# A change to a kernel

A Trainium2 kernel in raw Bass. Each change is traced through the code before it is run; then its result is given, and at the end why.

## The inputs

From the reference program:

~~~python
kernel_name = 'mk_gnn_resnorm_d4_gnn_r64_590b6a'
~~~

The reference program's inputs, by name, type and shape:

~~~text
x: float32 [50000, 256]
src: int32 [25000]
dst: int32 [25000]
edge_type_16: int32 [25000]
edge_type_24: int32 [25000]
edge_weight: float32 [25000]
L0_gnn_W: float32 [256, 512]
L0_gnn_gamma: float32 [256]
L0_gnn_beta: float32 [256]
L1_gnn_W1: float32 [16, 64, 4, 4]
L1_gnn_root1: float32 [256, 256]
L1_gnn_bias1: float32 [256]
L1_gnn_W2: float32 [16, 64, 4, 4]
L1_gnn_root2: float32 [256, 256]
L1_gnn_bias2: float32 [256]
L2_gnn_relation_emb: float32 [24, 256]
L2_gnn_fc_w: float32 [256, 512]
L2_gnn_fc_b: float32 [256]
L3_gnn_W1: float32 [256, 256]
L3_gnn_b1: float32 [256]
L3_gnn_W2: float32 [256, 256]
L3_gnn_b2: float32 [256]
~~~

## The kernel

This version passes the check below. Parts that the changes do not touch are left out, as marked.

~~~python
from contextlib import ExitStack
import numpy as np
import concourse.bass as bass
from concourse import mybir
F32 = mybir.dt.float32
BF16 = mybir.dt.bfloat16
F16 = mybir.dt.float16
I32 = mybir.dt.int32
ALU = mybir.AluOpType
ACT = mybir.ActivationFunctionType
AX = mybir.AxisListType
P = 128
N_NODES, D, N_EDGES = 50000, 256, 25000
TILES = -(-N_NODES // P)
ROWS = TILES * P
RING = 8
# ... lines 17 to 23 stand in the diff
R1, R2 = 16, 24
ROW = D + 2 * R2
# ... lines 26 to 38 stand in the diff
class Graph:
    def __init__(self, sb, name, shares):
        self.meta = sb(f"{name}_meta", [P, ITEMS, FIELDS], F32)
        self.keep = sb(f"{name}_keep", [P, ITEMS], F32)
        if shares:
            self.first = sb(f"{name}_first", [P, ITEMS], F32)
            self.share = sb(f"{name}_share", [P, ITEMS], F32)
        self.table = sb(f"{name}_table", [1, 4, ITEMS], I32)
        self.octet_row = sb(f"{name}_octet_row", [1, ITEMS // OCT], I32)
        self.groups = sb(f"{name}_groups", [1, 1], I32)
    def prepare(self, sb, name):
        self.buckets = {k: sb(f"{name}_{k}", [P, TILES + 1], I32 if k.startswith("int") else F32)
                        for k in ("count", "end", "base", "seed", "int", "int2")}
class Relations:
    def __init__(self, sb):
        self.place = sb("rel_place", [EP, EC], I32)
        self.source = sb("rel_source", [EP, EC], I32)
        self.index = sb("rel_index", [P, CHUNKS], I32)
        self.kind = sb("rel_kind", [1, CHUNKS], I32)
# ... lines 58 to 64 stand in the diff
    def __enter__(self):
        self.ctx.__enter__()
        return self
    def sem(self, name):
        s = self.ctx.enter_context(self.nc.semaphore(f"{self.name}_{name}"))
# ... lines 70 to 73 left out
    def sb(self, name, shape, dt):
        return self.ctx.enter_context(self.nc.sbuf_tensor(f"{self.name}_{name}", shape, dt))
# ... lines 76 to 86 left out
class Landing:
    def __init__(self, sb, name, size=CHUNK_SLOTS * D):
# ... lines 89 to 93 left out
def load_groups(eng, graph):
    return eng.value_load(graph.groups[0:1, 0:1], min_val=-(-TILES // RING), max_val=-(-MAX_ITEMS // RING))
def move_tiles(sp, graph, s, tiles, source, result, target, later=(), lead=0):
# ... lines 97 to 99 left out
    def rows_of(n, field, first_item):
        sp.load(regs[n], graph.table[0:1, field, bass.ds(first_item, RING)])
        return [sp.snap(r, min_val=0, max_val=ALL_ROWS - P) for r in regs[n]]
    def load(stream, row, slot, used=None):
        buffer, origin, loaded, done, _ = stream
# ... lines 105 to 139 left out
def gather_rows(pool, graph, s, index, gathered, source, extra=0, field=OTHER, count=N_NODES, between=None, wide=False, clear=False):
# ... lines 141 to 180 left out
def ring_sems(ph, x_done, g_done="g_done", residual=False):
# ... lines 182 to 193 left out
    def step(self, instruction):
        self.count += 1
        instruction.then_inc(self.sem, 1)
        self.eng.wait_ge(self.sem, self.count)
class Scatter:
    LISTS = 20
    def __init__(self, pool, sems, target, place, source):
        self.pool, self.sems, self.target, self.place, self.source, self.sent = pool, sems, target, place, source, 0
    def send(self, column):
        part = self.sent // self.LISTS
        if part >= 2 and self.sent % self.LISTS == 0:
            self.pool.wait_ge(self.sems[part % 2], part // 2 * self.LISTS * 16)
        self.pool.indirect_dma_start(self.target, bass.IndirectOffsetOnAxis(ap=self.place[:, column:column + 1], axis=0),
                                     self.source(column), None).then_inc(self.sems[part % 2], 16)
        self.sent += 1
    def finish(self):
        for k in range(2):
            sent = sum(n // self.LISTS % 2 == k for n in range(self.sent))
            if sent:
                self.pool.wait_ge(self.sems[k], sent * 16)
# ... lines 214 to 216 left out
        self.iota = sb("iota", [P, TILES + 1], F32)
# ... lines 218 to 220 left out
        self.ones_row = sb("ones_row", [P, TILES + 1], F32)
        self.zero_row = sb("zero_row", [P, TILES + 1], BF16)
        self.ones = sb("ones", [P, P], F32)
        self.ones_b = sb("ones_b", [P, P], BF16)
# ... lines 225 to 227 left out
        self.before = sb("before", [P, P], BF16)
# ... lines 229 to 231 left out
        made, numbered, spared = ph.sem("made"), ph.sem("numbered"), ph.sem("spared")
# ... lines 233 to 260 left out
class Tables:
# ... lines 262 to 270 left out
    def make(self, dve, c, graphs, chain):
        KEEP = self.KEEP
        for o in range(2):
            b = graphs[o].buckets
            n = TILES
            for q in range(ITEM_CHUNKS):
# ... lines 277 to 279 left out
                for what, out in (("base", self.base), ("end", self.end)):
                    chain.step(dve.scalar_tensor_tensor(self.junk[:, 0:n], c.iota[:, 0:n], self.tile_id[:, o, q:q + 1],
                                                        b[what][:, 0:n], ALU.is_equal, ALU.mult,
# ... lines 283 to 286 left out
            chain.step(dve.tensor_scalar(v[:, LOAD, :], self.tile_id[:, o, :], float(TILES - 1), float(P), ALU.min, ALU.mult))
            chain.step(dve.tensor_scalar(v[:, LAST, :], self.end[:], -1.0, 0.0, ALU.add, ALU.max))
            chain.step(dve.tensor_tensor(self.tmp[:], self.end[:], c.item_id[:], ALU.subtract))
            chain.step(dve.tensor_scalar(self.tmp[:], self.tmp[:], 1.0, None, ALU.is_equal))
# ... lines 291 to 294 left out
            chain.step(dve.tensor_scalar(self.gi[:, o:o + 1], b["end"][:, n - 1:n], float(RING - 1), None, ALU.add))
            chain.step(dve.tensor_single_scalar(graphs[o].groups[0:1, 0:1], self.gi[0:1, o:o + 1], RING.bit_length() - 1,
                                                op=ALU.logical_shift_right))
    def turn(self, nc, sp, graphs, item_rows, s_rows, s_table):
# ... lines 299 to 305 left out
        for o in range(2):
            g = graphs[o]
# ... lines 308 to 311 left out
    def number(self, dve, graphs, chain):
        for g in graphs:
            rows = g.table[:, LOAD, :].rearrange("a (o k) -> a o k", k=OCT)
            chain.step(dve.tensor_scalar(g.octet_row[:], rows[:, :, 0], float((TILES - OCT) * P), None, ALU.min))
            chain.step(dve.tensor_tensor(self.rows_on[:], rows, g.octet_row[:].unsqueeze(2).broadcast_to([1, ITEMS // OCT, OCT]),
# ... lines 317 to 339 stand in the diff
        passed_chunks = ph.sb("passed_chunks", [1, CHUNKS, R1], F32)
        chunk_kind = ph.sb("chunk_kind", [1, CHUNKS], F32)
        bucket_i = ph.sb("bucket_i", [EP, 2, EC], I32)
        local_i = ph.sb("local_i", [EP, 2, EC], I32)
        keys = ph.sb("keys", [EP, 2, WIDTH + EC], F32)
        values = going_on[:].rearrange("p r c -> p (r c)")[:, 0:2 * (WIDTH + EC)].rearrange("p (o c) -> p o c", o=2)
        junk = seen[:].rearrange("p r c -> p (r c)")[:, 0:JUNKS * (WIDTH + EC)].rearrange("p (o c) -> p o c", o=JUNKS)
# ... lines 347 to 355 stand in the diff
        s_in, s_dve, s_keys = ph.sem("in"), ph.sem("dve"), ph.sem("keys")
        s_per_row, s_before_row = ph.sem("per_row"), ph.sem("before_row")
        s_hot, s_hist, s_start = ph.sem("hot"), ph.sem("hist"), ph.sem("start")
        s_counts, s_total, s_offset, s_values = (ph.sem(n) for n in ("counts", "total", "offset", "values"))
        s_rank, s_empty = ph.sem("rank"), ph.sem("empty")
        s_int, s_split, s_placed = ph.sem("int"), ph.sem("split"), ph.sem("placed")
        s_rec, s_pads, s_nobody, s_weights = (ph.sem(n) for n in ("rec", "pads", "nobody", "weights"))
        s_tab, s_rows, s_table = ph.sem("tab"), ph.sem("rows"), ph.sem("table")
        s_out, s_rel = ([ph.pool_dma_sem(f"{n}{k}") for k in range(2)] for n in ("out", "rel"))
        tables = Tables(ph, spread)
        def flat(t):
            return t[:].rearrange("p o c -> p (o c)")
        with nc.Block() as block:
            @block.sync
            def _(sp):
                for k, column in enumerate((src, dst, kind16, kind24)):
                    sp.dma_start(raw[:, k, :], column.rearrange("(p c) -> p c", p=EP)).then_inc(s_in, 16)
# ... lines 373 to 379 stand in the diff
                loads = load_weights(nc, sp, s_weights, w, parts, a)
                sp.wait_ge(s_tab, 1)
                tables.turn(nc, sp, graphs, item_rows, s_rows, s_table)
                sp.wait_ge(s_pads, 48)
                sp.wait_ge(s_weights, loads * 16)
            @block.vector
            def _(dve):
                chain = Chain(dve, s_dve)
                dve.tensor_copy(keys[:, :, 0:WIDTH], c.iota[0:EP, :].unsqueeze(1).broadcast_to([EP, 2, WIDTH]))
                dve.wait_ge(s_in, 80)
                for o in range(2):
                    chain.step(dve.tensor_single_scalar(bucket_i[:, o, :], raw[:, o, :], 7, op=ALU.logical_shift_right))
                    dve.tensor_copy(keys[:, o, WIDTH:], bucket_i[:, o, :]).then_inc(s_keys, 1)
                    chain.step(dve.tensor_single_scalar(local_i[:, o, :], raw[:, o, :], P - 1, op=ALU.bitwise_and))
                    dve.tensor_copy(rec[o][:, :, OTHER].bitcast(I32), raw[:, 1 - o, :])
                    dve.tensor_copy(rec[o][:, :, NODE], local_i[:, o, :])
                dve.tensor_copy(rec[1][:, :, KIND], raw[:, 2, :])
                dve.tensor_copy(rec[0][:, :, KIND], raw[:, 3, :])
                dve.memset(rec[0][:, :, MESSAGE], 0.0)
                for o in range(2):
                    chain.step(dve.tensor_copy(rec[o][:, :, WEIGHT], wt[:]))
# ... lines 401 to 422 stand in the diff
                chain.step(dve.tensor_copy(message_i[:], message[:]))
                dve.tensor_copy(rec[1][:, :, MESSAGE].bitcast(I32), message_i[:])
                dve.tensor_single_scalar(message_chunk[:], message_i[:], 7, op=ALU.logical_shift_right)
                chain.step(dve.tensor_single_scalar(message_lane[:], message_i[:], P - 1, op=ALU.bitwise_and))
                dve.scalar_tensor_tensor(relations.place[:], message_lane[:], float(CHUNKS), message_chunk[:],
                                         ALU.mult, ALU.add)
# ... lines 429 to 439 stand in the diff
                    for o in range(2):
                        n = column * 2 + o
                        if n >= JUNKS:
                            dve.wait_ge(s_rank, n + 1 - JUNKS)
                        width = WIDTH + column
# ... lines 445 to 469 stand in the diff
                    b = graphs[o].buckets
                    dve.wait_ge(s_total, o + 1)
                    chain.step(dve.tensor_scalar(b["int"][:], total[o][:], float(P - 1), None, ALU.add))
                    chain.step(dve.tensor_single_scalar(b["int2"][:], b["int"][:], 7, op=ALU.logical_shift_right))
                    chain.step(dve.tensor_scalar(b["count"][:], b["int2"][:], 1.0, None, ALU.max))
                    chain.step(dve.tensor_tensor_scan(b["end"][:], c.ones_row[:], b["count"][:], 0.0, ALU.mult, ALU.add))
                    chain.step(dve.tensor_tensor(b["base"][:], b["end"][:], b["count"][:], ALU.subtract))
                    dve.tensor_scalar(b["seed"][:], b["base"][:], float(P), None, ALU.mult).then_inc(s_start, 1)
                for o in range(2):
                    dve.wait_ge(s_offset, o + 1)
                    dve.tensor_copy(values[:, o, 0:WIDTH], hist[o][0:EP, :]).then_inc(s_values, 1)
# ... lines 481 to 496 stand in the diff
                dve.wait_ge(s_table, 32)
                tables.number(dve, graphs, chain)
# ... lines 499 to 515 stand in the diff
                    pe.wait_ge(s_counts, o + 1)
                    pe.matmul(total[o][:], c.ones_b[0:EP, :], row_counts[:, o, :], start=True, stop=True).then_inc(s_total, 1)
                for o in range(2):
                    pe.matmul(hist[o][0:EP, :], c.before[0:EP, 0:EP], row_counts[:, o, :], start=True, stop=False)
                    pe.wait_ge(s_start, o + 1)
                    pe.matmul(hist[o][0:EP, :], c.ones[0:1, 0:EP], graphs[o].buckets["seed"][0:1, :], start=False, stop=True)\
                        .then_inc(s_offset, 1)
            @block.gpsimd
            def _(pool):
                for g in graphs:
                    pool.memset(g.meta[:, :, NODE:WEIGHT], -1.0)
                    pool.memset(g.meta[:, :, WEIGHT], 0.0).then_inc(s_empty, 1)
                    pool.memset(g.meta[:, :, MESSAGE].bitcast(I32), FAR)
                    pool.memset(g.meta[:, :, OTHER].bitcast(I32), FAR).then_inc(s_empty, 1)
# ... lines 530 to 543 stand in the diff
    eng.wait_ge(sem, value)
    eng.sem_inc(s["passed"], 1)
def one_hot(dve, c, graph, out, item, weight, sem):
    dve.tensor_scalar(out, c.iota[:, 0:P], graph.meta[:, bass.ds(item, 1), NODE],
                      weight, ALU.is_equal, ALU.mult).then_inc(sem, 1)
class Pair:
    def __init__(self, group, n):
# ... lines 551 to 554 left out
        self.both = slice(self.slot, self.slot + 2)
# ... lines 556 to 568 left out
def keep_busy(pe, c, spare, n):
    for _ in range(n):
        pe.matmul(spare, c.ones_b[:], c.zero_row[:], start=True, stop=True)
def run_pairs(eng, graph, steps):
    groups = load_groups(eng, graph)
    for n in range(-max(ahead for _, ahead in steps), 0):
        for step, ahead in steps:
            if n + ahead >= 0:
                step(Pair(0, n + ahead))
    with eng.Fori(0, groups) as g:
# ... lines 579 to 584 left out
        for step, ahead in steps:
# ... lines 586 to 591 left out
class Norm:
    def __init__(self, ph, name, eps, slots=RING):
# ... lines 594 to 610 left out
    def spread(self, act, pair, values):
# ... lines 612 to 622 left out
    def apply(self, act, s, pair, result, values, scale=None, done=None):
        pass_wait(act, s, self.shifted, pair.number + 1)
        for _, k in pair.each():
# ... lines 626 to 629 left out
def mean_layer(nc, c, graph, w, gamma, beta, eps, x_in, x_both, x_out, relations, edges, records, rel_source, landing):
    PAIRS_FIXED = TILES // RING * PAIRS
    with Phase(nc, "l0") as ph:
# ... lines 633 to 637 left out
        index = ph.sb("index", [P, RING, 1], I32)
# ... lines 639 to 645 left out
        s_records, s_sources = ([ph.pool_dma_sem(f"{n}{k}") for k in range(2)] for n in ("records", "sources"))
        inner, outer = Norm(ph, "inner", eps), Norm(ph, "outer", eps)
        with nc.Block() as block:
            @block.sync
            def _(sp):
                store_regs, load_regs = ([sp.alloc_register(f"l0_{n}_{k}") for k in range(RING)] for n in ("store", "load"))
                def rows_of(regs, field, first_item):
                    sp.load(regs, graph.table[0:1, field, bass.ds(first_item, RING)])
                    return [sp.snap(r, min_val=0, max_val=ALL_ROWS - P) for r in regs]
# ... lines 655 to 663 left out
                with sp.Fori(0, hops) as g:
# ... lines 665 to 674 left out
                    sp.wait_ge(s["stored"][slot], (hops * 2 + 1) * 16)
                    sp.sem_inc(s["passed"], 1)
                for slot in range(HOP):
                    sp.wait_ge(in_both[slot], (hops + 1) * 16)
# ... lines 679 to 685 stand in the diff
                    for n in range(pair * SCATTERS_LATER // PAIRS_FIXED, (pair + 1) * SCATTERS_LATER // PAIRS_FIXED):
                        if n < EC:
                            by_dst.send(n)
                        elif SOURCES_BEFORE + n - EC < EC:
                            sources.send(SOURCES_BEFORE + n - EC)
                gather_rows(pool, graph, s, index, gathered, x_in, extra=2, between=between, wide=True, clear=True)
                by_dst.finish()
                sources.finish()
                assert by_dst.sent == EC and sources.sent == EC - SOURCES_BEFORE
            @block.vector
            def _(dve):
                def make(pair):
                    for j, k in pair.each():
                        one_hot(dve, c, graph, hot[:, k, :], j, graph.meta[:, bass.ds(j, 1), WEIGHT], s["made"])
                def accumulate(pair):
                    for j, k in pair.each():
# ... lines 702 to 706 left out
                        one_hot(dve, c, graph, hot[:, (k + 2) % RING, :], j + 2, graph.meta[:, bass.ds(j + 2, 1), WEIGHT],
# ... lines 708 to 730 left out
                dve.memset(landing.slots(CHUNK_SLOTS)[:, RING:, :], 0.0).then_inc(s["rest_cleared"], 1)
# ... lines 732 to 769 left out
def count_edges_and_message(nc, c, graphs, all_node_rows, relations, records, rel_source, name, blocks, x_in, messages, landing):
    HALF = RING // 2
# ... lines 772 to 774 left out
    PAIRS_ALL = CHUNKS // 2
    graph, node_rows = graphs[1], all_node_rows[1]
    assert LOOKED <= PAIRS_ALL
    with Phase(nc, name) as ph:
        R = CHUNK_RING
        wide = ph.sb("wide", [P, 2, R1, P], F32)
        gathered, message = landing.slots(CHUNK_SLOTS), ph.sb("message", [P, R, D], F32)
# ... lines 782 to 784 left out
        total = ph.sb("total", [P, R1, ITEMS], F32)
# ... lines 786 to 795 left out
        s = {k: ph.sem(k) for k in ("made", "counted", "taken", "zeroed", "passed", "name_turned", "named", "named_out",
                                    "summed", "hot_t", "kind2", "looked", "own", "shared", "chain", "last", "meta", "indexed",
# ... lines 798 to 800 left out
        s_g = [ph.pool_dma_sem(f"g{k}") for k in range(CHUNK_SLOTS // 2)]
        with nc.Block() as block:
            @block.sync
            def _(sp):
# ... lines 805 to 808 left out
                    sp.dma_start(rows[:, 2 * pair:2 * pair + 2, :], message[:, 2 * n:2 * n + 2, :]).then_inc(s_stored[n], 16)
                def load_names(g):
                    if g >= 2:
                        sp.wait_ge(s["hot_t"], g - 1)
# ... lines 813 to 819 stand in the diff
                    sp.dma_start(all_node_rows[1 - o].rearrange("(q p) n -> p q n", p=P),
                                 names[:, o * ITEM_CHUNKS:(o + 1) * ITEM_CHUNKS, :]).then_inc(s["named_out"], 16)
                sp.wait_ge(s["named_out"], 32)
                for g in range(2):
# ... lines 824 to 829 left out
                with sp.Fori(COUNTED // 2, (groups + 1) // 2) as both:
                    for h in range(2):
                        first = sp.snap((both + 1) * 2 * RING + h * RING, min_val=0, max_val=ITEMS - RING)
# ... lines 833 to 838 left out
                for n in range(R // 2):
                    sp.wait_ge(s_stored[n], CHUNKS // R * 16)
                sp.wait_ge(s["wide"], 16)
            @block.gpsimd
            def _(pool):
# ... lines 844 to 846 left out
                for chunk in range(CHUNKS):
                    slot = chunk % CHUNK_SLOTS
                    if chunk >= CHUNK_SLOTS:
                        pool.wait_ge(s["turned"], (chunk - CHUNK_SLOTS) // 2 + 1)
# ... lines 851 to 854 left out
            def _(dve):
                def kinds(out, item, n):
                    return dve.tensor_tensor(out, graph.meta[:, bass.ds(item, n), KIND].unsqueeze(2).broadcast_to([P, n, R1]),
                                             c.iota[:, 0:R1].unsqueeze(1).broadcast_to([P, n, R1]), ALU.is_equal)
                def make(item, half):
                    quad = slice(half * HALF, (half + 1) * HALF)
                    dve.tensor_tensor(hot[:, quad, :], graph.meta[:, bass.ds(item, HALF), NODE].unsqueeze(2).broadcast_to([P, HALF, P]),
                                      c.iota[:, 0:P].unsqueeze(1).broadcast_to([P, HALF, P]), ALU.is_equal)
                    kinds(kind[:, quad, :], item, HALF).then_inc(s["made"], 1)
# ... lines 864 to 869 left out
                def look(j, h, lap):
                    dve.wait_ge(row_in[h], (lap + 1) * 16)
                    dve.sem_inc(s["passed"], 1)
                    dve.tensor_scalar(hot_t[:, h], row[:, h], c.item_id[:, 0:1], None, ALU.is_equal).then_inc(s["hot_t"], 1)
# ... lines 874 to 888 left out
                dve.wait_ge(s["meta"], 16)
# ... lines 890 to 921 left out
                dve.tensor_scalar(graph.share[:], graph.share[:], 1.0, None, ALU.max).then_inc(s["chain"], 1)
# ... lines 923 to 951 left out
            def _(pe):
                regs = [pe.alloc_register(f"kind_{name}_{k}") for k in range(R)]
                last_regs = [pe.alloc_register(f"last{k}") for k in range(RING)]
                def turn(pair):
                    n = pair % (CHUNK_SLOTS // 2)
                    pe.wait_ge(s_g[n], (pair // (CHUNK_SLOTS // 2) + 1) * 32)
# ... lines 958 to 991 left out
                pe.wait_ge(s["meta"], 16)
# ... lines 993 to 1021 left out
def message_phase(nc, c, relations, name, blocks, x_in, messages, landing):
    with Phase(nc, name) as ph:
        R = CHUNK_RING
# ... lines 1025 to 1030 left out
        s_wide, s_turned, s_xt, s_product, s_message, s_out = (
# ... lines 1032 to 1034 left out
        s_g = [ph.pool_dma_sem(f"g{k}") for k in range(CHUNK_SLOTS // 2)]
        laps = CHUNKS // R
        with nc.Block() as block:
# ... lines 1038 to 1051 left out
            def _(pool):
                limit = pool.alloc_register(f"limit_{name}")
                pool.reg_mov(limit, N_NODES - 1)
                for chunk in range(CHUNKS):
                    slot = chunk % CHUNK_SLOTS
                    if chunk >= CHUNK_SLOTS:
                        pool.wait_ge(s_turned, (chunk - CHUNK_SLOTS) // 2 + 1)
# ... lines 1059 to 1120 left out
def relation_layer(nc, c, graph, name, root, bias, eps, x_in, messages, x_out, landing, residual=None, project=None):
# ... lines 1122 to 1386 left out
class InverseRoot:
# ... lines 1388 to 1392 left out
    def guess(self, act, shift, pair):
        pair.wait(act, self.have_v)
        act.activation(self.log[:, pair.both], self.v[:, pair.both], ACT.Ln, scale=float(2 ** LN_SCALE)).then_inc(self.logged, 1)
# ... lines 1396 to 1431 left out
        for step, ahead in steps:
# ... lines 1433 to 1438 left out
def part(step, n):
    return lambda o: step(o, n)
OWN_FIRST, OWN_LAST = 0, OCT
def attention_hop(nc, c, graph, name, node_rows, w, x_in, x_out, landing, residual=None):
# ... lines 1443 to 1446 left out
    with Phase(nc, name) as ph:
# ... lines 1448 to 1513 left out
        with nc.Block() as block:
            @block.sync
            def _(sp):
# ... lines 1517 to 1541 left out
                def load_heads(octet):
# ... lines 1543 to 1546 left out
                    sp.dma_start(head[:, octet.both, :], tiles[:, :, D + R2:]).then_inc(in_head[octet.half], 16)
# ... lines 1548 to 1596 left out
            def _(pool):
# ... lines 1598 to 1611 left out
                def gather(octet):
                    for h in range(2):
                        quad = slice(h * 4, h * 4 + 4)
# ... lines 1615 to 1656 left out
            def _(dve):
# ... lines 1658 to 1673 left out
                def scores(o):
# ... lines 1675 to 1677 left out
                    dve.tensor_tensor(both[:], ps_a, gathered[:, o.both, D:D + R2], ALU.add).then_inc(s["both"], 1)
# ... lines 1679 to 1693 left out
                def add_self(o, h):
                    at = slots_of(dve, dve_regs)
# ... lines 1696 to 1749 left out
                def add_residual(o):
                    at = slots_of(dve, dve_regs)
# ... lines 1752 to 1836 left out
            def _(pe):
# ... lines 1838 to 1849 left out
                def own_rows(o, n):
                    at = slots_of(pe, own_regs)
# ... lines 1852 to 1873 left out
                def spread(o):
# ... lines 1875 to 1890 left out
                def look_up(o):
# ... lines 1892 to 1897 left out
                    at = slots_of(pe, pe_regs)
# ... lines 1899 to 1942 left out
class WeightParts:
    def __init__(self, sb):
        self.fc = sb("fc", [P, 2, 2 * D + 1], F32)
        self.rel = sb("rel", [P, 2, R2], F32)
        self.bias2 = sb("bias2", [P, D], F32)
def load_weights(nc, sp, s_weights, w, parts, a):
# ... lines 1949 to 1962 left out
    for dst, src in loads:
        sp.dma_start(dst, src).then_inc(s_weights, 16)
    with nc.allow_non_contiguous_dma(reason="256 values once"):
        sp.dma_start(parts.fc[:, :, 2 * D:], a["L2_gnn_fc_b"].rearrange("(b p o) -> p b o", p=P, o=1)).then_inc(s_weights, 16)
    return len(loads) + 1
def combine_weights(nc, c, w, parts, graph, records):
    with Phase(nc, "weights") as ph:
        ps_h = ph.ps("h", [P, 2 * D])
        ps_t = ph.ps("t", [P, 2 * D])
        s_in, s_v, s_fc = ph.sem("in"), ph.sem("v"), ph.sem("fc")
        fc, rel = parts.fc, parts.rel
# ... lines 1974 to 1980 stand in the diff
                chain = Chain(dve, s_v)
                dve.memset(w.eps[:], EPS)
                dve.memset(w.shift[:], float(np.log(2.0) * LN_SCALE / 2))
                chain.step(dve.tensor_tensor(w.l3_bias[:], w.l3_bias[:], parts.bias2[:], ALU.add))
                dve.wait_ge(s_fc, 1)
                chain.step(dve.tensor_copy(w.heads[:].rearrange("p f r -> p (f r)"), ps_h[:, 0:4 * R2]))
                chain.step(dve.tensor_copy(w.heads_bias[:], ps_t[:, 0:R2].unsqueeze(1).broadcast_to([P, OCT, R2])))
            @block.tensor
            def _(pe):
                for f in range(2):
                    for side in range(2):
                        out = ps_h[:, (f * 2 + side) * R2:(f * 2 + side + 1) * R2]
# ... lines 1993 to 1995 left out
                for b in range(2):
                    last = pe.matmul(ps_t[:, 0:R2], fc[:, b, 2 * D:].broadcast_to([P, P]), rel[:, b, :], start=(b == 0), stop=(b == 1))
                last.then_inc(s_fc, 1)
def build(nc, a, out):
    def dram(name, shape, dt=F32):
        return nc.dram_tensor(name, shape, dt).ap()
    with ExitStack() as ctx:
        def sb(name, shape, dt):
            return ctx.enter_context(nc.sbuf_tensor(name, shape, dt))
# ... lines 2005 to 2011 stand in the diff
        node_rows = [dram(f"node_rows{o}", (ITEMS, P), F16) for o in range(2)]
        x1, h, x3 = (dram(n, (ALL_ROWS, D)) for n in ("x1", "h", "x3"))
        x2, z = (dram(n, (ALL_ROWS, ROW)) for n in ("x2", "z"))
        with ExitStack() as first:
# ... lines 2016 to 2019 left out
            edges = Edges(sb_first)
            make_constants(nc, c)
            with ExitStack() as prep:
                def sb_prep(name, shape, dt):
                    return prep.enter_context(nc.sbuf_tensor(name, shape, dt))
                for g, n in zip(graphs, ("src", "dst")):
                    g.prepare(sb_prep, n)
                parts = WeightParts(sb_prep)
                sort_edges(nc, c, [a[n] for n in ("src", "dst", "edge_type_16", "edge_type_24", "edge_weight")],
                           graphs, relations, edges, item_records, item_rows, rel_source, w, parts, a)
                combine_weights(nc, c, w, parts, by_src, item_records[0])
            landing = Landing(sb_first, "first")
            mean_layer(nc, c, by_src, w.l0, w.gamma, w.beta, w.eps, a["x"], a["x_both"], x1, relations, edges,
                       item_records[1], rel_source, landing)
            count_edges_and_message(nc, c, graphs, node_rows, relations, item_records[1], rel_source, "ma", a["L1_gnn_W1"], x1,
                                    messages, landing)
            relation_layer(nc, c, by_dst, "l1a", w.root[0], w.bias[0], w.eps, x1, messages, h, landing)
            message_phase(nc, c, relations, "mb", a["L1_gnn_W2"], h, messages, landing)
            relation_layer(nc, c, by_dst, "l1b", w.root[1], w.bias[1], w.eps, h, messages, x2, landing, residual=x1,
                           project=w.heads)
        landing = Landing(sb, "last", HOP * ROW)
        attention_hop(nc, c, by_src, "l2a", node_rows[0], w, x2, z, landing)
        attention_hop(nc, c, by_src, "l2b", node_rows[0], w, z, x3, landing, residual=x2)
        interaction_layer(nc, c, by_dst, w.l3[0], w.l3[1], w.l3_bias, w.eps, x3, out, landing)
def laid_out(inputs):
    a = {k: np.asarray(v) for k, v in inputs.items()}
# ... lines 2046 to 2051 stand in the diff
    for k in ("L1_gnn_W1", "L1_gnn_W2"):
        wide = np.zeros((32, 4, 2, R1, 32, 4), np.float32)
        for b in range(32):
            wide[b, :, :, :, b, :] = a[k].reshape(R1, 2, 32, 4, 4)[:, :, b].transpose(2, 1, 0, 3)
        a[k] = wide.reshape(P, 2, R1, P)
    return {k: np.ascontiguousarray(v) for k, v in a.items()}
def kernel(**inputs):
# ... lines 2059 to 2062 left out
    aps = {k[3:]: nc.dram_tensor(k, v.shape, mybir.dt.from_np(v.dtype), kind="ExternalInput").ap()
# ... lines 2064 to 2068 left out
~~~

## The check

Each version is built for the chip and then run in the instruction-level simulator with its race detector on. The run must end, and the outputs must be finite and agree with the reference within bounds. A version can fail by a data race, a semaphore race, a deadlock, NaN or inf, wrong values, a read of memory that it has not written, or a refusal by the build. The simulator fills memory that was never written with NaN and refuses most reads of bytes that still belong to an earlier tile.

## Change 1, to the kernel above

~~~diff
--- before.py
+++ after.py
@@ -17,7 +17,8 @@
 HOP, OCT = 16, 8
 ALL_ROWS = ROWS + HOP * P
 PAIRS = RING // 2
-EP, EC = 125, 200
+EP, EC = P, 196
+NO_NODE = TILES * P
 MAX_ITEMS = TILES + N_EDGES // P
 ITEM_CHUNKS = -(-(MAX_ITEMS + 3 * RING) // P)
 ITEMS = ITEM_CHUNKS * P
@@ -26,13 +27,14 @@
 GROUP = 32
 CHUNK_RING = 8
 CHUNK_SLOTS = 24
-CHUNKS = -(-(N_EDGES // P + R1) // CHUNK_SLOTS) * CHUNK_SLOTS
+CHUNKS = -(-(N_EDGES // P + R1 + 1) // CHUNK_SLOTS) * CHUNK_SLOTS
 MESSAGES = CHUNKS * P
 EPS = 1e-5
 FAR = 1 << 20
-SOURCES_BEFORE = 100
+SOURCES_BEFORE = 104
 SCATTERS_LATER = 2 * EC - SOURCES_BEFORE
-assert EP * EC == N_EDGES and max(R1, R2) < GROUP
+RECORD_ROW = 1024
+assert EP * EC >= N_EDGES and max(R1, R2) < GROUP and ITEMS <= RECORD_ROW
 OTHER, NODE, KIND, WEIGHT, MESSAGE = range(5)
 FIELDS = 5
 LOAD, STORE, LAST, SLOT = range(4)
@@ -58,7 +60,7 @@
 class Edges:
     def __init__(self, sb):
         self.records = sb("dst_records", [EP, EC, FIELDS], F32)
-        self.place = sb("dst_place", [EP, EC], I32)
+        self.places = sb("places", [EP, 2, EC], I32)
 class Phase:
     def __init__(self, nc, name):
         self.nc, self.name, self.sems, self.ctx = nc, name, [], ExitStack()
@@ -317,23 +319,26 @@
                                          ALU.subtract))
             chain.step(dve.tensor_single_scalar(g.table[:, SLOT, :].rearrange("a (o k) -> a o k", k=OCT), self.rows_on[:], 7,
                                                 op=ALU.logical_shift_right))
+def by_item(records):
+    return records.rearrange("(p i) f -> p i f", p=P)[:, 0:ITEMS, :]
 def sort_edges(nc, c, arrays, graphs, relations, edges, item_records, item_rows, rel_source, w, parts, a):
     src, dst, kind16, kind24, weight = arrays
-    QUAD, WIDTH, JUNKS = RING // 2, TILES + 1, 4
-    FIRST_RANKS = 128
+    BATCH, WIDTH, JUNKS = 7, TILES + 1, 4
+    FIRST_RANKS = 126
+    RELATIONS = R1 + 1
+    assert EC % BATCH == 0
     with Phase(nc, "sort") as ph:
         raw = ph.sb("raw", [EP, 4, EC], I32)
         wt = ph.sb("wt", [EP, EC], F32)
         rec = [ph.sb("rec", [EP, EC, FIELDS], F32), edges.records]
-        place = [ph.sb("place", [EP, EC], I32), edges.place]
         nobody = ph.sb("nobody", [P, CHUNKS], I32)
-        spread = ph.sb("in_relation", [P, R1 * EC], F32)
+        spread = ph.sb("in_relation", [P, RELATIONS * EC], F32)
         in_relation = spread[0:EP, :].rearrange("p (r c) -> p r c", c=EC)
-        going_on = ph.sb("going_on", [EP, R1, EC], F32)
-        seen = ph.sb("seen", [EP, R1, EC], F32)
-        per_row = ph.sb("per_row", [EP, R1], BF16)
-        chunks_i, chunks_i2 = ph.sb("chunks_i", [P, R1], I32), ph.sb("chunks_i2", [P, R1], I32)
-        chunks, last_chunk, first_place = (ph.sb(k, [P, R1], F32) for k in ("chunks", "last_chunk", "first_place"))
+        going_on = ph.sb("going_on", [EP, RELATIONS, EC], F32)
+        seen = ph.sb("seen", [EP, RELATIONS, EC], F32)
+        per_row = ph.sb("per_row", [EP, RELATIONS], BF16)
+        chunks_i, chunks_i2 = ph.sb("chunks_i", [P, RELATIONS], I32), ph.sb("chunks_i2", [P, RELATIONS], I32)
+        chunks, last_chunk, first_place = (ph.sb(k, [P, RELATIONS], F32) for k in ("chunks", "last_chunk", "first_place"))
         message = ph.sb("message", [EP, EC], F32)
         message_i, message_chunk, message_lane = (ph.sb(k, [EP, EC], I32) for k in ("message_i", "message_chunk",
                                                                                    "message_lane"))
@@ -347,9 +352,8 @@
         row_counts = ph.sb("row_counts", [EP, 2, WIDTH], BF16)
         rank_f = spread[0:EP, WIDTH:WIDTH + 2 * EC].rearrange("p (o c) -> p o c", o=2)
         rank_i = ph.sb("rank_i", [EP, 2, EC], I32)
-        item_i = ph.sb("item_i", [EP, 2, EC], I32)
         lane_i = ph.sb("lane_i", [EP, 2, EC], I32)
-        onehot = ph.sb("onehot", [P, 2, RING, WIDTH], BF16)
+        onehot = ph.sb("onehot", [P, 2, BATCH, WIDTH], BF16)
         ps_rel = ph.ps("rel", [P, 2 * D])
         hist = [ph.ps(f"hist{o}", [P, TILES + 1]) for o in range(2)]
         total = [ph.ps(f"total{o}", [P, TILES + 1]) for o in range(2)]
@@ -373,7 +377,7 @@
                 sp.dma_start(wt[:], weight.rearrange("(p c) -> p c", p=EP)).then_inc(s_in, 16)
                 sp.wait_ge(s_empty, 4)
                 for o in range(2):
-                    sp.dma_start(item_records[o].rearrange("(p i) f -> p i f", p=P), graphs[o].meta[:])\
+                    sp.dma_start(by_item(item_records[o]), graphs[o].meta[:])\
                         .then_inc(s_pads, 16)
                 sp.wait_ge(s_nobody, 1)
                 sp.dma_start(rel_source.rearrange("(p c) o -> p (c o)", p=P), nobody[:]).then_inc(s_pads, 16)
@@ -401,22 +405,22 @@
                 dve.memset(going_on[:], 1.0)
                 dve.tensor_copy(relations.source[:], raw[:, 0, :])
                 chain.step(dve.tensor_tensor(in_relation,
-                                             rec[1][:, :, KIND].unsqueeze(1).broadcast_to([EP, R1, EC]),
-                                             c.iota[0:EP, 0:R1].unsqueeze(2).broadcast_to([EP, R1, EC]), ALU.is_equal))
+                                             rec[1][:, :, KIND].unsqueeze(1).broadcast_to([EP, RELATIONS, EC]),
+                                             c.iota[0:EP, 0:RELATIONS].unsqueeze(2).broadcast_to([EP, RELATIONS, EC]), ALU.is_equal))
                 chain.step(dve.memset(going_on[:, :, 0:1], 0.0))
                 chain.step(dve.tensor_tensor_scan(seen[:].rearrange("p r c -> p (r c)"),
                                                   going_on[:].rearrange("p r c -> p (r c)"),
                                                   in_relation.rearrange("p r c -> p (r c)"), 0.0, ALU.mult, ALU.add))
                 dve.tensor_copy(per_row[:], seen[:, :, EC - 1]).then_inc(s_per_row, 1)
                 dve.wait_ge(s_before_row, 1)
-                chain.step(dve.tensor_scalar(chunks_i[:], ps_rel[:, R1:2 * R1], float(P - 1), None, ALU.add))
+                chain.step(dve.tensor_scalar(chunks_i[:], ps_rel[:, RELATIONS:2 * RELATIONS], float(P - 1), None, ALU.add))
                 chain.step(dve.tensor_single_scalar(chunks_i2[:], chunks_i[:], 7, op=ALU.logical_shift_right))
                 chain.step(dve.tensor_copy(chunks[:], chunks_i2[:]))
-                chain.step(dve.tensor_tensor_scan(last_chunk[:], c.ones_row[:, 0:R1], chunks[:], 0.0, ALU.mult, ALU.add))
+                chain.step(dve.tensor_tensor_scan(last_chunk[:], c.ones_row[:, 0:RELATIONS], chunks[:], 0.0, ALU.mult, ALU.add))
                 chain.step(dve.tensor_tensor(chunks[:], last_chunk[:], chunks[:], ALU.subtract))
                 chain.step(dve.tensor_scalar(chunks[:], chunks[:], float(P), -1.0, ALU.mult, ALU.add))
-                chain.step(dve.tensor_tensor(first_place[0:EP, :], chunks[0:EP, :], ps_rel[0:EP, 0:R1], ALU.add))
-                chain.step(dve.tensor_tensor(seen[:], seen[:], first_place[0:EP, :].unsqueeze(2).broadcast_to([EP, R1, EC]),
+                chain.step(dve.tensor_tensor(first_place[0:EP, :], chunks[0:EP, :], ps_rel[0:EP, 0:RELATIONS], ALU.add))
+                chain.step(dve.tensor_tensor(seen[:], seen[:], first_place[0:EP, :].unsqueeze(2).broadcast_to([EP, RELATIONS, EC]),
                                              ALU.add))
                 chain.step(dve.tensor_tensor(seen[:], seen[:], in_relation, ALU.mult))
                 chain.step(dve.tensor_reduce(message[:], seen[:].rearrange("p r c -> p c r"), AX.X, ALU.add))
@@ -429,11 +433,11 @@
                 dve.drain().then_inc(s_rec, 1)
                 dve.wait_ge(s_keys, 2)
                 def find_buckets():
-                    with dve.Fori(0, EC // RING) as g:
-                        for k in range(RING):
-                            dve.wait_ge(s_hist, (g * RING + k) * 2 + 2)
+                    with dve.Fori(0, EC // BATCH) as g:
+                        for k in range(BATCH):
+                            dve.wait_ge(s_hist, (g * BATCH + k) * 2 + 2)
                             for o in range(2):
-                                at = dve.snap(g * RING + (o * (WIDTH + EC) + WIDTH + k))
+                                at = dve.snap(g * BATCH + (o * (WIDTH + EC) + WIDTH + k))
                                 dve.tensor_scalar(onehot[0:EP, o, k, :], c.iota16[0:EP, :], flat(keys)[:, bass.ds(at, 1)],
                                                   None, ALU.is_equal).then_inc(s_hot, 1)
                 def find_rank(column):
@@ -445,25 +449,21 @@
                         dve.scalar_tensor_tensor(junk[:, n % JUNKS, 0:width], keys[:, o, 0:width],
                                                  keys[:, o, width:width + 1], values[:, o, 0:width], ALU.is_equal, ALU.mult,
                                                  accum_out=rank_f[:, o, column:column + 1]).then_inc(s_rank, 1)
-                def place_part(quad, part):
-                    at = slice(quad * QUAD, (quad + 1) * QUAD)
+                def place_part(batch, part):
+                    at = slice(batch * BATCH, (batch + 1) * BATCH)
                     if part == 0:
-                        dve.wait_ge(s_rank, (quad + 1) * QUAD * 2)
+                        dve.wait_ge(s_rank, (batch + 1) * BATCH * 2)
                         dve.tensor_copy(rank_i[:, :, at], rank_f[:, :, at]).then_inc(s_int, 1)
                     elif part == 1:
-                        dve.wait_ge(s_int, quad + 1)
-                        dve.tensor_single_scalar(item_i[:, :, at], rank_i[:, :, at], 7, op=ALU.logical_shift_right)\
-                            .then_inc(s_split, 1)
-                        dve.tensor_single_scalar(lane_i[:, :, at], rank_i[:, :, at], P - 1, op=ALU.bitwise_and)\
-                            .then_inc(s_split, 1)
+                        dve.wait_ge(s_int, batch + 1)
+                        dve.tensor_scalar(lane_i[:, :, at], rank_i[:, :, at], P - 1, RECORD_ROW.bit_length() - 1,
+                                          ALU.bitwise_and, ALU.logical_shift_left).then_inc(s_split, 1)
                     else:
-                        dve.wait_ge(s_split, quad * 2 + 2)
-                        for o in range(2):
-                            dve.scalar_tensor_tensor(place[o][:, at], lane_i[:, o, at], float(ITEMS), item_i[:, o, at],
-                                                     ALU.mult, ALU.add).then_inc(s_placed, 1)
-                chain.step(dve.memset(values[:, :, WIDTH:], 1.0))
+                        dve.wait_ge(s_split, batch + 1)
+                        dve.scalar_tensor_tensor(edges.places[:, :, at], rank_i[:, :, at], 7, lane_i[:, :, at],
+                                                 ALU.logical_shift_right, ALU.bitwise_or).then_inc(s_placed, 1)
                 find_buckets()
-                dve.wait_ge(s_hist, 2 * (EC + RING))
+                dve.wait_ge(s_hist, 2 * (EC + BATCH))
                 for o in range(2):
                     dve.tensor_copy(row_counts[:, o, :], hist[o][0:EP, :]).then_inc(s_counts, 1)
                 for o in range(2):
@@ -481,16 +481,16 @@
                 dve.wait_ge(s_values, 2)
                 for column in range(EC):
                     find_rank(column)
-                    quad, part = column // QUAD - 1, column % QUAD
-                    if quad >= 0 and part < 3:
-                        place_part(quad, part)
+                    batch, part = column // BATCH - 1, column % BATCH
+                    if batch >= 0 and part < 3:
+                        place_part(batch, part)
                     if column == FIRST_RANKS - 1:
                         tables.make(dve, c, graphs, chain)
                         dve.drain().then_inc(s_tab, 1)
                 for part in range(3):
-                    place_part(EC // QUAD - 1, part)
+                    place_part(EC // BATCH - 1, part)
                 chain.step(dve.tensor_tensor(passed_chunks[:],
-                                             last_chunk[0:1, :].unsqueeze(1).broadcast_to([1, CHUNKS, R1]),
+                                             last_chunk[0:1, 0:R1].unsqueeze(1).broadcast_to([1, CHUNKS, R1]),
                                              c.iota[0:1, 0:CHUNKS].unsqueeze(2).broadcast_to([1, CHUNKS, R1]), ALU.is_le))
                 chain.step(dve.tensor_reduce(chunk_kind[:], passed_chunks[:], AX.X, ALU.add))
                 dve.tensor_scalar(relations.kind[:], chunk_kind[:], float(R1 - 1), None, ALU.min)
@@ -499,17 +499,17 @@
             @block.tensor
             def _(pe):
                 pe.wait_ge(s_per_row, 1)
-                pe.matmul(ps_rel[0:EP, 0:R1], c.before[0:EP, 0:EP], per_row[:], start=True, stop=True)
-                pe.matmul(ps_rel[:, R1:2 * R1], c.ones_b[0:EP, :], per_row[:], start=True, stop=True).then_inc(s_before_row, 1)
+                pe.matmul(ps_rel[0:EP, 0:RELATIONS], c.before[0:EP, 0:EP], per_row[:], start=True, stop=True)
+                pe.matmul(ps_rel[:, RELATIONS:2 * RELATIONS], c.ones_b[0:EP, :], per_row[:], start=True, stop=True).then_inc(s_before_row, 1)
                 pe.wait_ge(s_keys, 2)
-                for _ in range(RING):
+                for _ in range(BATCH):
                     for o in range(2):
                         pe.matmul(hist[o][:], c.zeros_b[0:EP, :], c.zero_row[0:EP, :], start=True, stop=True)\
                             .then_inc(s_hist, 1)
-                with pe.Fori(0, EC // RING) as g:
-                    for k in range(RING):
+                with pe.Fori(0, EC // BATCH) as g:
+                    for k in range(BATCH):
                         for o in range(2):
-                            pe.wait_ge(s_hot, (g * RING + k) * 2 + (o + 1))
+                            pe.wait_ge(s_hot, (g * BATCH + k) * 2 + (o + 1))
                             pe.matmul(hist[o][0:EP, :], c.ident_b[0:EP, 0:EP], onehot[0:EP, o, k, :], start=False, stop=True,
                                       skip_group_check=True).then_inc(s_hist, 1)
                 for o in range(2):
@@ -530,14 +530,14 @@
                 pool.memset(nobody[:], FAR).then_inc(s_nobody, 1)
                 pool.wait_ge(s_pads, 48)
                 sources = Scatter(pool, s_rel, rel_source[:], relations.place, lambda column: relations.source[:, column:column + 1])
-                records = Scatter(pool, s_out, item_records[0][:], place[0], lambda column: rec[0][:, column, :])
+                records = Scatter(pool, s_out, item_records[0][:], edges.places[:, 0, :], lambda column: rec[0][:, column, :])
                 pool.wait_ge(s_rec, 1)
                 for column in range(SOURCES_BEFORE):
                     sources.send(column)
-                for quad in range(EC // QUAD):
-                    pool.wait_ge(s_placed, 2 * quad + 2)
-                    for q in range(QUAD):
-                        records.send(quad * QUAD + q)
+                for batch in range(EC // BATCH):
+                    pool.wait_ge(s_placed, batch + 1)
+                    for q in range(BATCH):
+                        records.send(batch * BATCH + q)
                 records.finish()
                 sources.finish()
 def pass_wait(eng, s, sem, value):
@@ -679,7 +679,7 @@
                     sp.sem_inc(s["passed"], 1)
             @block.gpsimd
             def _(pool):
-                by_dst = Scatter(pool, s_records, records[:], edges.place, lambda column: edges.records[:, column, :])
+                by_dst = Scatter(pool, s_records, records[:], edges.places[:, 1, :], lambda column: edges.records[:, column, :])
                 sources = Scatter(pool, s_sources, rel_source[:], relations.place,
                                   lambda column: relations.source[:, column:column + 1])
                 def between(pair):
@@ -813,7 +813,7 @@
                     sp.dma_start(row[:, g % 2], node_rows[g * RING:(g + 1) * RING, :].partition_broadcast(P))\
                         .then_inc(row_in[g % 2], 16)
                 sp.dma_start(relations.index[:], rel_source.rearrange("(p c) o -> p (c o)", p=P)).then_inc(s["indexed"], 16)
-                sp.dma_start(graph.meta[:], records.rearrange("(p i) f -> p i f", p=P)).then_inc(s["meta"], 16)
+                sp.dma_start(graph.meta[:], by_item(records)).then_inc(s["meta"], 16)
                 sp.dma_start(wide[:], blocks).then_inc(s["wide"], 16)
                 sp.wait_ge(s["named"], 2 * ITEM_CHUNKS)
                 for o in range(2):
@@ -1974,7 +1974,7 @@
         with nc.Block() as block:
             @block.sync
             def _(sp):
-                sp.dma_start(graph.meta[:], records.rearrange("(p i) f -> p i f", p=P)).then_inc(s_in, 16)
+                sp.dma_start(graph.meta[:], by_item(records)).then_inc(s_in, 16)
                 sp.wait_ge(s_in, 16)
             @block.vector
             def _(dve):
@@ -2005,7 +2005,7 @@
         c, w = Constants(sb), Weights(sb)
         graphs = [Graph(sb, "by_src", False), Graph(sb, "by_dst", True)]
         by_src, by_dst = graphs
-        item_records = [dram(f"item_records{o}", (P * ITEMS, FIELDS)) for o in range(2)]
+        item_records = [dram(f"item_records{o}", (P * RECORD_ROW, FIELDS)) for o in range(2)]
         rel_source = dram("rel_source_rows", (MESSAGES, 1), I32)
         messages = dram("messages", (MESSAGES, D))
         item_rows = [(dram(f"rows_i{o}", (3, ITEMS), I32), dram(f"rows_f{o}", (ITEMS,))) for o in range(2)]
@@ -2046,6 +2046,8 @@
     x = np.zeros((ALL_ROWS, D), np.float32)
     x[:N_NODES] = a["x"]
     a["x"] = x
+    for k, other in (("src", NO_NODE), ("dst", NO_NODE), ("edge_type_16", R1), ("edge_type_24", R2), ("edge_weight", 0)):
+        a[k] = np.concatenate([a[k], np.full(EP * EC - N_EDGES, other, a[k].dtype)])
     a["x_both"] = np.concatenate([x, x.reshape(-1, P, 2, P).transpose(0, 3, 2, 1).reshape(ALL_ROWS, D)], axis=1)
     for k in ("L0_gnn_W", "L2_gnn_relation_emb", "L3_gnn_W1", "L3_gnn_W2"):
         a[k] = a[k].T
~~~

### Trace

1. The hunks, in order.
- Constants: `EP, EC = P, 196` replaces 125, 200; `NO_NODE`, `RECORD_ROW = 1024` and `SOURCES_BEFORE = 104` are set; `CHUNKS` has one more relation.
- `Edges.places` [128, 2, 196] replaces the two `place` tensors.
- `by_item` views DRAM records at row pitch 1024, limited to `ITEMS`.
- `sort_edges`: `BATCH = 7`, `FIRST_RANKS = 126`, `RELATIONS = 17`; `spread`, `going_on`, `seen`, `per_row` and the chunk tensors grow; `item_i` goes; `onehot` has 7 slots.
- Relation scans and `ps_rel` columns go from 16 to 17.
- `find_buckets` and `place_part` run in sevens; one `s_split` and one `s_placed` per batch; the memset of `values[:, :, WIDTH:]` is removed.
- The TensorE loops and the GpSimd scatters follow in sevens.
- Mean layer, count phase, `combine_weights` and `item_records` take the new layout.
- `laid_out` appends 88 padding edges.

2. Sizes. TILES = 391, WIDTH = 392, 128·196 = 25088, so there are 88 pads. 127·196 = 24892, so the pads are row 127, columns 108 to 195. A pad's bucket is 50048 >> 7 = 391, the last `iota` column of 392. MAX_ITEMS = 391 + 195 = 586, plus 24 is 610, so ITEMS = 640 ≤ 1024. CHUNKS: 195 + 17 = 212 rounds to 216, and 211 also rounded to 216.

3. Does the scatter address match the record layout? The place is `rank >> 7 | (rank & 127) << 10`, since `RECORD_ROW.bit_length() - 1` is 10. The item is at most 639, under 1024, so the OR is an addition. `by_item` reads columns 0 to 639 of each 1024-row group, all prefilled by the pad DMA from `meta`. The int32 operands use bitwise ALU operations, which the Trainium skill (DVE scalar operands page) describes as exact in raw-bit mode. Address and reader agree.

4. Do the histogram semaphores balance? TensorE's zeroing gives 14 increments of `s_hist`. First trip, g=0 k=0: VectorE waits for 2, writes slot 0 and raises `s_hot` to 2; TensorE waits for 1 and 2. At g=1, k=0 VectorE waits for 16, which is 14 zeroings plus column 0's two matmuls, so slot 0 is free. Last, g=27 k=6: the wait is for 392, and afterwards `2 * (EC + BATCH)` = 406 = 14 + 392. Balanced, with 28·7 = 196.

5. Placement batches. At column 7 `place_part(0, 0)` waits `s_rank` ≥ 14; columns 0 to 7 have been issued, giving 16. Part 1 at column 8 waits `s_int` ≥ 1, and part 2 at column 9 waits `s_split` ≥ 1. A middle batch, 13, begins at column 98 and waits for 196. The last, 27, runs after the loop and waits for 392 = 2·196. GpSimd waits `s_placed` ≥ batch + 1, one increment covering both `o`, ending at 28. These counts close.

6. Scatter totals. SCATTERS_LATER = 392 − 104 = 288 and PAIRS_FIXED = 48·4 = 192. Thus n runs 0 to 287: 196 `by_dst` sends, then source columns 104 to 195, 92 sends. That meets `sources.sent == EC - SOURCES_BEFORE`.

7. Aliases. `values` takes 2·588 = 1176 of `going_on`'s 17·196 = 3332 words, and `junk` 4·588 = 2352 of `seen`'s 3332. `rank_f` occupies `spread` words 392 to 783. What else `Tables` puts into `spread` is in left-out lines. Every alias of `going_on` is bounded.

8. The removed memset: who now writes `values[:, :, WIDTH:]`? The only writers of that storage are `dve.memset(going_on[:], 1.0)`, then `dve.memset(going_on[:, :, 0:1], 0.0)`, then `dve.tensor_copy(values[:, o, 0:WIDTH], hist[o][0:EP, :])`. The copy covers flat words 0 to 391 and 588 to 979. The tails are 392 to 587 and 980 to 1175, left with the scan's contents. The bytes are written, so there is no uninitialised read. Are they all 1.0, though?

9. The zeroes lie at multiples of EC = 196: 0, 196, 392, 588, 784, 980, and so on. Word 392 = 2·196 is `values[:, 0, WIDTH]`, and 980 = 5·196 is `values[:, 1, WIDTH]`. Both tails therefore begin with 0.0, followed by 195 ones. No later visible line resets them, and the scan only reads `going_on`.

10. What those words weigh. `find_rank(column)` sums `values[:, o, 0:width]` where `keys[:, o, 0:width]` equals the edge's key, with width = 392 + column. The first 392 entries supply the bucket's starting rank for the row; entry 392 + j should add 1 for each earlier edge j of the same bucket. For column 0, width is 392, so word 392 is not read and the rank is right. For column 1, word 392 is read: if edge 1 shares edge 0's bucket, it receives start + 0, the same rank as edge 0. At column 100, every match with edge 0 is likewise missed; at column 195 too. Matches with edges 1 and later count correctly.

11. Does this occur on the data? Edge 0 is an ordinary edge in all 128 rows. If endpoints are spread about evenly over 391 buckets, each row has about 195/391 = 0.5 later matches, roughly 128 across the rows and two graphs, in about 100 rows. Within a row, later members of that bucket all shift down by one: two records take one place, and the last reserved place keeps the prefilled pad (NODE −1, weight 0). One edge is lost per affected row and graph.

12. Is anything downstream protective? `records.send` and `by_dst.send` scatter by these places with no duplicate handling. The Trainium skill's DMA page says a repeated index leaves one writer's data. Near columns can also be in flight together, since `Scatter` first waits at send 40; a detector following actual rows could call that a race. Collisions at distant columns are ordered by the part waits and still lose records.

13. Pads. Their weight is 0, kind 16 selects no real relation and kind 24 is past R2. Their source 50048 exceeds the printed limit `N_NODES - 1` in the message phase. How attention treats kind 24 is in left-out lines and supplies no finding. In `ps_rel`, columns 0 to 33 fit one bank, and `passed_chunks` uses 16 relations.

14. Weighing. Semaphore counts and layouts close. The removed memset leaves 0.0 at column 0's counting word in both halves, which follows from 392 = 2·196 on every schedule. Duplicate ranks drop edges, yielding finite but incorrect aggregates. A race report over colliding scatters is possible, but less sure. The forecast is wrong values.

Verdict before the run: it gives wrong values (chance of passing: 4 in 100).

### Result

The version failed with a data race.

~~~text
RaceCondition: Single-core race (core 0)
WRITE(item_records0) without proper synchronization with prior op WRITE(item_records0) that updates sort_out0 to 16, but this WRITE only waited on sort_out0 >= 0. Both are SDMA packets (numbered per (queue, engine) ring, over the whole run, in the order their producers registered them): prior is packet #104 on SWDGE queue 0 (qPoolDynamic) engine 13; current is packet #106 on SWDGE queue 0 (qPoolDynamic) engine 13: same ring (engine 13), but no packet from #104 up to (not including) #106 carries DMB or WB, and a bit on the later packet itself orders nothing before it. Remedy: DMB or WB on the e [cut]
Prior Instruction I-1944 :  PL DMACopy out=[dt.float32@item_records0_set:[[5, 131072], [1, 5]]] in=[dt.float32@sort_rec_set:[[980, 128], [1, 5]], dt.int32@places_set:[[392, 128], [1, 1]], R[Pool_last_index_1942]] queue=qPoolDynamic mode=Copy oob_is_err=True cce_op=AluOpType.bypass single_packet=False ant_dge_precooked=False  update:S[sort_out0]+=16
Current Instruction I-1950 :  PL DMACopy out=[dt.float32@item_records0_set:[[5, 131072], [1, 5]]] in=[dt.float32@sort_rec_set+10:[[980, 128], [1, 5]], dt.int32@places_set+2:[[392, 128], [1, 1]], R[Pool_last_index_1948]] queue=qPoolDynamic mode=Copy oob_is_err=True cce_op=AluOpType.bypass single_packet=False ant_dge_precooked=False  update:S[sort_out0]+=16
~~~

## Trying a fix

Steps 8 to 12 found this. `rec+10` and `places+2` are column 2, colliding with column 0: packets #104 and #106 follow 104 source scatters. The repair must put 1.0 in words 392 and 980; the deleted memset does so. The message's remedy is cut.

~~~diff
--- before.py
+++ after.py
@@ -463,4 +463,5 @@
                         dve.scalar_tensor_tensor(edges.places[:, :, at], rank_i[:, :, at], 7, lane_i[:, :, at],
                                                  ALU.logical_shift_right, ALU.bitwise_or).then_inc(s_placed, 1)
+                chain.step(dve.memset(values[:, :, WIDTH:], 1.0))
                 find_buckets()
                 dve.wait_ge(s_hist, 2 * (EC + BATCH))
~~~

The memset runs after the chained scan that last reads `going_on`, and before any rank is taken; the histogram copies leave the tails alone. Each earlier edge then counts 1, so places are distinct and the scatters may overlap in time. No allocation grows, and only the chain's own count rises by one. The new places arithmetic looks sound, since column 1 was not reported. The pad edges' path through left-out attention and gather lines is the remaining risk, a modest one. Chance of passing: 85 in 100.

The patched version passed the check.

The run confirms that ranks are distinct with every tail word at 1.0 and that the pads pass too; the patched version was not run on a chip. That column 1 was not reported is no evidence for the places arithmetic, as the try had it: it may share no bucket with column 0 in any row. The pass is that evidence. This cures the fault. It gives up only the change's removal of the memset, and adds no wait between scatters. Both graphs' tails are covered by the one line, and the printed code shows no other place to mend.

## Why change 1 failed

The deciding rule is in the message: the later write "only waited on sort_out0 >= 0". The Trainium skill's DMA page likewise says that, within one queue of one DMA engine, an earlier descriptor's write need not have finished when a later one completes. Scatters in flight together are therefore safe only while their places differ. Before the change, the memset of the tails ensured that: with EC = 200 the same overlay also put a zero inside each tail. A chip would be harmed (not run): two records take one place and one is lost.

The trace in hindsight. Steps 8 to 10 found the true cause; the wrong step is 14, which ranked wrong values first because a race was "possible, but less sure". Step 12 had the material, "`Scatter` first waits at send 40", but did not estimate it.

In `send`, the wait needs `part >= 2`, so sends 0 to 39 wait on no earlier send. On evenly spread endpoints a row has about 39/391, or 0.1, matches of column 0 within columns 1 to 39. Over 128 rows that is about 13 matches in graph 0, so a colliding pair is nearly certain. The detector stops there, before outputs are compared.

Step 12 also stretches the DMA page: its repeated-index rule is for an index repeated within one DMA, and here the repeats lie in two DMAs. In step 11, "about 100 rows" should, if the endpoints within each row are spread evenly in both graphs, be about 100 pairs of a row and a graph, or some 81 distinct rows. The pass of the patched version bears out that step 13's pads hide no second fault that the check sees.

To carry over. When a change removes an initialisation of an aliased buffer that feeds scatter indices, compute what the alias leaves in those words. If indices can then repeat, look for two scatters with a common index that no wait orders, before the first wait or between later ones, because the race detector stops the run before wrong values are compared.
